# A change to a kernel

A Trainium2 kernel in raw Bass. Each change is traced through the code before it is run; then its result is given, and at the end why.

## The inputs

From the reference program:

~~~python
kernel_name = 'mk_seq_postln_d2_jaxref_r8_5b15f9'
~~~

The reference program's inputs, by name, type and shape:

~~~text
L0_attn_x: float32 [1, 1024, 512]
L0_attn_w_attn: float32 [1536, 512]
L0_attn_w_proj: float32 [512, 512]
L0_attn_adapter_wte: float32 [10, 512]
L0_attn_gating: float32 [1]
L0_ffn_Wq: float32 [64, 512]
L0_ffn_Wr: float32 [48, 64]
L0_ffn_aux_keys: float32 [128, 64]
L0_ffn_aux_values: float32 [128, 512]
L0_ffn_Wvd: float32 [32, 512]
L0_ffn_Wvu: float32 [512, 32]
L0_ffn_Wu1: float32 [128, 512]
L0_ffn_bu1: float32 [128]
L0_ffn_Wu2: float32 [1, 128]
L0_ffn_bu2: float32 [1]
L0_ffn_gate_w1: float32 []
L0_ffn_gate_bias: float32 []
L0_ffn_log_rel: float32 [128]
L1_attn_Wq: float32 [512, 512]
L1_attn_Wk: float32 [512, 128]
L1_attn_Wv: float32 [512, 128]
L1_attn_Wo: float32 [512, 512]
L1_ffn_gate_w: float32 [1376, 512]
L1_ffn_up_w: float32 [1376, 512]
L1_ffn_down_w: float32 [512, 1376]
L1_ffn_gate_scale: float32 []
L1_ffn_up_scale: float32 []
L1_ffn_down_scale: float32 []
~~~

## The kernel

This version passes the check below. Parts that the changes do not touch are left out, as marked.

~~~python
from contextlib import ExitStack
from itertools import accumulate
import numpy as np
import concourse.bass as bass
from concourse import mybir
F32 = mybir.dt.float32
BF16 = mybir.dt.bfloat16
F32R = mybir.dt.float32r
ALU = mybir.AluOpType
ACT = mybir.ActivationFunctionType
AX = mybir.AxisListType.X
P = 128
T, C = 1024, 512
H, D = 32, 16
NT = T // P
KC = C // P
CH = T // 512
R = 4
NG = H // R
KV1 = 8
NPART = 3
# ... lines 22 to 25 left out
ADP = 10
HPT = P // D
AW = HPT * ADP
BOT, RDIM, NSLOT, VB, HU = 64, 48, 128, 32, 128
# ... lines 30 to 34 left out
NPB = 4
NS, NK = 6, 3
M_X, M_XT, M_V, M_O, M_S = 0, 16384, 32768, 49152, 81920
M_P, M_VG, M_W, M_F, M_SMALL, M_ID = 131072, 147456, 155648, 180224, 196608, 207040
# ... lines 39 to 41 left out
def view(arena, offset, dims, dtype=F32, parts=P):
    n = int(np.prod(dims))
    size = 4 if dtype == F32 else 2
    assert offset % 4 == 0 and (n * size) % 4 == 0
    ap = arena[0:parts, offset // 4:offset // 4 + n * size // 4]
    if dtype != F32:
        ap = ap.bitcast(dtype)
    if len(dims) > 1:
        names = "abcd"[:len(dims)]
        ap = ap.rearrange(f"p ({' '.join(names)}) -> p {' '.join(names)}",
                          **{k: int(v) for k, v in zip(names, dims)})
    return ap
class Chain:
    def __init__(self, engine, semaphore):
        self.engine, self.semaphore, self.count = engine, semaphore, 0
    def __call__(self, instruction):
        self.later(instruction)
        self.all()
    def later(self, instruction):
        self.count += 1
        instruction.then_inc(self.semaphore, 1)
    def all(self):
        self.engine.wait_ge(self.semaphore, self.count)
def build(nc, d, out):
    with ExitStack() as stack:
        base = -(-nc.sbuf_base // 32) * 32
        stack.enter_context(nc.sbuf_tensor("fence", [P, MAP_END // 4], F32))
        def at(name, offset, shape, dtype=F32):
            return nc.alloc_sbuf_tensor_at(name, shape, dtype, offset=base + offset)
        x_tok = at("x_tok", M_X, [P, NT, C])
        xT = at("xT", M_XT, [P, KC, T])
        v_tok = at("v_tok", M_V, [P, NT, C])
        arena_o = at("arena_o", M_O, [P, 8192])
# ... lines 75 to 78 left out
        arena_w = at("arena_w", M_W, [P, 6144])
        arena_f = at("arena_f", M_F, [P, 4096])
        small = at("small", M_SMALL, [P, 2600])
        ident = at("ident", M_ID, [P, P])
# ... lines 83 to 85 left out
        wv0_hl = [at(f"wv0_{n}", M_S + 24576 * n + 16384, [P, KC, C], F32R) for n in range(2)]
        x0_hl = [at("x0_h", M_XT, [P, KC, T], F32R), at("x0_l", M_X, [P, KC, T], F32R)]
# ... lines 88 to 90 left out
        wo_hl = [[at(f"wo{n}_h", M_W + 16384, [P, KC, C], F32R),
# ... lines 92 to 94 left out
        psum = stack.enter_context(nc.psum_tensor("psum", [P, 8, 512], F32))
        q_parts = [nc.dram_tensor(f"q_parts{n}", [H, NPART, D, T], BF16, kind="Internal").ap()
                   for n in range(2)]
        k_parts = [nc.dram_tensor(f"k_parts{n}", [NPART, D, h, T], BF16, kind="Internal").ap()
# ... lines 99 to 104 left out
        wvu_b = view(small, 4288, [C], parts=VB)
# ... lines 106 to 110 left out
        bu2, gate_w1, gate_bias, gating, s_gate, s_up, s_down = (scal[:, n:n + 1] for n in range(7))
        ones = view(small, 8932, [P])
        eps = view(small, 9444, [1])
        ad = dict(
            a_rep=view(arena_f, 8192, [KC, AW]),
            ak_bd=view(arena_f, 9472, [KC, AW]),
# ... lines 117 to 123 stand in the diff
        load_and_project(nc, d, 0, dict(
            ad=ad, stacked=stacked,
            x_tok=x_tok, v_tok=v_tok, arena_o=arena_o, arena_p=arena_p, arena_w=arena_w,
            arena_f=arena_f, ident=ident, ident_b=ident_b, maskb=maskb, psum=psum, v_grp=v_grp,
            w_hl=w0_hl, wv_hl=wv0_hl, x_hl=x0_hl, q_parts=q_parts[0], k_parts=k_parts[0], ones=ones, eps=eps,
            small_loads=[
                (wq_b, d["f_wqT"]), (wr_b, d["f_wrT"]), (akey_b, d["f_akeyT"]), (av_b, d["f_avT"]),
                (wvd_b, d["f_wvdT"]), (wvu_b, d["f_wvuT"]), (wu1_b, d["f_wu1T"]),
                (wu2_b, d["f_wu2T"]), (bu1_b, d["f_bu1"]), (logrel_b, d["f_logrel"]),
                *[(scal[:, n:n + 1], d[k]) for n, k in enumerate(
                    ["f_bu2", "f_gate_w1", "f_gate_bias", "gating", "s_gate", "s_up", "s_down"])],
# ... lines 135 to 142 stand in the diff
        finish_attention(nc, 0, d, x_loaded, x_tok, xT, ad["y"], arena_o, arena_s, w1_raw, wo[1],
                         wo_hl[0], yT_hl, ident, eps, psum, None, None)
        lookup(nc, x_tok, xT, arena_o, arena_s, arena_p, w1_raw, w1_hl, x1_hl, ident, ones, eps, psum,
               wq_b, wr_b, akey_b, av_b, wvd_b, wvu_b, wu1_b, wu2_b, bu1_b, logrel_b,
               bu2, gate_w1, gate_bias, wo[1], wo_hl[1])
        att = Phase(nc, "att1", recycle=True)
        stacked = StackedOperands(att, 1, arena_s, q_parts[1], k_parts[1])
        load_and_project(nc, d, 1, dict(
            stacked=stacked,
            x_tok=x_tok, v_tok=v_tok, arena_o=arena_o, arena_p=arena_p, arena_w=arena_w,
            arena_f=arena_f, ident=ident, ident_b=ident_b, maskb=maskb, psum=psum, v_grp=v_grp,
            w_hl=w1_hl, x_hl=x1_hl, q_parts=q_parts[1], k_parts=k_parts[1], ones=ones, eps=eps,
            small_loads=[]))
# ... lines 156 to 160 left out
class Phase:
    def __init__(self, nc, name, recycle=False):
        self.nc, self.name, self.stack, self.sems = nc, name, ExitStack(), []
        self.recycle = recycle
    def __enter__(self):
        return self
    def sem(self, name):
        self.sems.append(self.nc.alloc_semaphore(f"{self.name}_{name}"))
        return self.sems[-1]
    def block(self):
        return self.stack.enter_context(self.nc.Block())
    def __exit__(self, *what):
        self.stack.__exit__(*what)
        if self.recycle and what[0] is None:
            self.nc.clear_and_free_semaphores(self.sems)
            self.nc.all_engine_barrier()
def products(pe, out, lhs, rhs, before=None):
    for k in range(KC):
        if before:
            before(k)
        for n, (i, j) in enumerate(((0, 0), (0, 1), (1, 0))):
            last = pe.matmul(out, lhs[i](k), rhs[j](k), start=k + n == 0, stop=k == KC - 1 and n == 2)
    return last
def load_and_project(nc, d, layer, m):
# ... lines 185 to 191 left out
    q_rot = view(m["arena_o"], 0, [KC, T])
    raw = view(m["arena_o"], 16384, [2, 512])
# ... lines 194 to 196 left out
    psum, v_tok, (wh, wl), (xh, xl) = m["psum"], m["v_tok"], m["w_hl"], m["x_hl"]
# ... lines 198 to 209 left out
    units = units + keys if layer == 0 else keys + sorted(units, key=lambda u: u[1])
    pieces = []
    if layer == 0:
        pieces += [(kind, k, 0) for k in range(KC) for kind in "xw"]
        for kind, n0 in (("x", 512), ("w", C), ("w", 2 * C)):
            pieces += [(kind, k, n0) for k in range(KC)]
    batches = [(n, n + 2) for n in range(0, 2 * KC, 2)] \
        + [(n, n + KC) for n in range(2 * KC, len(pieces), KC)]
    def batch_of(n):
        return next(b for b, (first, end) in enumerate(batches) if first <= n < end)
    def cut_of(piece):
        kind, k, n0 = piece
        if kind == "w" and n0 == 2 * C:
# ... lines 223 to 236 stand in the diff
        return q_rot[:, t, 512 * c:512 * c + 512] if kind == "q" else k_rot[:, n % 2, :]
    with Phase(nc, f"proj{layer}") as ph:
        aux_loaded, tables = ph.sem("aux_loaded"), [ph.sem(f"tables{c}") for c in range(CH)]
        rot_loaded = ph.sem("rot_loaded")
        proj_ready, raw_ready, rot_ready = ph.sem("proj_ready"), ph.sem("raw_ready"), ph.sem("rot_ready")
        cos_ready, sin_ready, sum_ready = ph.sem("cos_ready"), ph.sem("sin_ready"), ph.sem("sum_ready")
        hi_ready, res_ready, mid_ready = ph.sem("hi_ready"), ph.sem("res_ready"), ph.sem("mid_ready")
        lo_ready = ph.sem("lo_ready")
        stored = [ph.sem(f"stored{s}") for s in range(NPB)]
# ... lines 246 to 251 stand in the diff
        @block.sync
        def _(sp):
            def load_tables(c):
                cs = slice(512 * c, 512 * c + 512)
                sp.dma_start(cos[:, cs], d[f"cos{layer}"][:, cs]).then_inc(tables[c], 16)
                sp.dma_start(sin[:, cs], d[f"sin{layer}"][:, cs]).then_inc(tables[c], 16)
            for n, (kind, k, n0) in enumerate(pieces):
# ... lines 259 to 262 left out
                sp.dma_start(cut_of(pieces[n])[0], src[P * k:P * k + P, n0:n0 + 512])\
# ... lines 264 to 268 left out
            if layer == 0:
                sp.dma_start(ad["a_rep"], d["a_repT"].rearrange("(k p) n -> p k n", p=P))\
                    .then_inc(ad_loaded, 16)
                sp.dma_start(ad["hm_k"], d["hm_k"]).then_inc(ad_loaded, 16)
                sp.dma_start(ad["hm_v"], d["hm_v"]).then_inc(ad_loaded, 16)
                n_aux = 0
                for dst, src in ((m["ident"][:, :], d["ident"]),
# ... lines 276 to 279 left out
                    sp.dma_start(dst, src).then_inc(aux_loaded, 16)
                    n_aux += 1
            for n, (kind, t, c) in enumerate(units):
                sp.wait_ge(lo_ready, n + 1)
                for j in range(NPART):
                    hs, cs = slice(HPT * t, HPT * t + HPT), slice(512 * c, 512 * c + 512)
                    sp.dma_start(m["q_parts"][hs, j, :, cs] if kind == "q" else
                                 m["k_parts"][j, :, hs, cs].rearrange("d h t -> h d t"),
                                 part(n, j)).then_inc(stored[n % NPB], 16)
                if layer == 1 and n == 6:
                    for s in range(NPB):
                        sp.wait_ge(stored[s], 16 * NPART)
                    m["stacked"].load_first(sp)
# ... lines 293 to 298 stand in the diff
            def rotate(n):
                pe.wait_ge(raw_ready, n + 1)
                if n == 0:
                    pe.wait_ge(rot_loaded, 16)
                if n >= 2:
# ... lines 304 to 318 stand in the diff
                    pe.wait_ge(cut_l, KC * ((2 if c == 0 else 3) if kind == "q" else 4))
                col = (0 if kind == "q" else C) + P * t
                products(pe, psum[:, n % 2, :],
                         [lambda k, a=a: a[:, k, col:col + P] for a in (wh, wl)],
                         [lambda k, a=a: a[:, k, 512 * c:512 * c + 512] for a in (xh, xl)],
                         (lambda k: pe.wait_ge(cut_l, 2 * k + 2)) if layer == 0 and n == 0 else None)\
# ... lines 325 to 345 stand in the diff
                         [lambda k, a=a: a[:, k, C + nk * P:n_out] for a in (wh, wl)],
                         [lambda k, a=a: a[:, k, 512 * c:512 * c + 512] for a in (xh, xl)])\
                    .then_inc(v_ready, 1)
            for c in range(CH):
                pe.wait_ge(v_copied, c + 1)
                for t in range(4):
                    last = pe.transpose(psum[:, 6 + c, P * t:P * t + P],
                                        v_T[:, c, P * t:P * t + P], m["ident"][:, :])
                last.then_inc(v_ready, 1)
        @block.scalar
        def _(act):
            def high(n):
                act.wait_ge(sum_ready, n + 1)
                if n >= NPB:
                    act.wait_ge(stored[n % NPB], 16 * NPART * (n // NPB))
                act.copy(part(n, 0), rotated(n)).then_inc(hi_ready, 1)
            def mid(n):
                act.wait_ge(res_ready, n + 1)
                act.copy(part(n, 1), t_cos[:, n % 2, :]).then_inc(mid_ready, 1)
            def cut_high(n):
                first, end = batches[batch_of(n)]
                act.wait_ge(arrived[batch_of(n)], 16 * (end - first))
                raw_piece, h, _ = cut_of(pieces[n])
# ... lines 369 to 377 stand in the diff
                if n >= 2:
                    mid(n - 2)
                act.wait_ge(proj_ready, n + 1)
                if n >= 2:
                    act.wait_ge(rot_ready, n - 1)
                    act.wait_ge(cos_ready, n - 1)
# ... lines 384 to 396 stand in the diff
            for c in range(CH if layer == 1 else 0):
                act.wait_ge(v_ready, CH + c + 1)
                act.copy(v_tok[:, 4 * c:4 * c + 4, 0:P],
                         psum[:, 6 + c, :].rearrange("p (t f) -> p t f", f=P)).then_inc(v_copied, 1)
        @block.vector
        def _(dve):
            def low(n):
# ... lines 404 to 409 stand in the diff
                dve.tensor_tensor(lo, raw_piece, h.bitcast(F32), ALU.subtract).then_inc(cut_l, 1)
            for n in range(min(len(pieces), 2 * KC)):
                cut_low(n)
            for n, (kind, t, c) in enumerate(units):
# ... lines 414 to 422 left out
                dve.tensor_tensor(t_cos[:, n % 2, :], raw[:, n % 2, :],
                                  cos[:, 512 * c:512 * c + 512], ALU.mult).then_inc(cos_ready, 1)
                dve.wait_ge(rot_ready, n + 1)
                if n >= 2:
# ... lines 427 to 449 stand in the diff
                pool.memset(m["v_grp"][:, :, :, :, D:VW], 1.0).then_inc(consts, 1)
                pool.memset(m["ones"], 1.0).then_inc(consts, 1)
                pool.memset(m["eps"], EPS).then_inc(consts, 1)
                pool.memset(m["maskb"][:, :], 0.0).then_inc(consts, 1)
                pool.memset(m["ident_b"][:, :], 0.0).then_inc(consts, 1)
                pool.wait_ge(consts, 5)
                pool.affine_select(out=m["maskb"][:, :], in_=m["maskb"][:, :], compare_op=ALU.is_ge,
                                   fill=-BIG, base=0, pattern=[[-1, P]], channel_multiplier=1)\
                    .then_inc(consts, 1)
                pool.affine_select(out=m["ident_b"][:, :], in_=m["ident_b"][:, :],
                                   compare_op=ALU.not_equal, fill=1.0, base=0, pattern=[[-1, P]],
                                   channel_multiplier=1).then_inc(consts, 1)
                pool.wait_ge(consts, 7)
            for n, (kind, t, c) in enumerate(units):
                s = n % 2
                pool.wait_ge(cos_ready, n + 1)
                pool.wait_ge(sin_ready, n + 1)
                if kind == "k" and n >= 2:
                    pool.wait_ge(hi_ready, n - 1)
                pool.tensor_tensor(rotated(n), t_cos[:, s, :], t_sin[:, s, :], ALU.add)\
                    .then_inc(sum_ready, 1)
                pool.wait_ge(sum_ready, n + 1)
# ... lines 472 to 556 stand in the diff
            .then_inc(cut, 1)
class StackedOperands:
    def __init__(self, ph, layer, arena_s, q_parts, k_parts):
# ... lines 560 to 566 left out
    def wait_stored(self, engine):
        for sem, value in self.stored:
            engine.wait_ge(sem, value)
# ... lines 570 to 576 left out
    def load_k(self, sp, g, c, copies=range(6)):
        cs = slice(512 * c, 512 * c + 512)
        dst = self.k[:, g % NK, :].rearrange("p (h t) -> p h t", t=T)
        for kp, rows in enumerate(((0, 1, 2), (3, 4), (5,))):
            heads = self.k_parts[kp, :, self.kr * g:self.kr * g + self.kr, cs]
# ... lines 582 to 589 left out
            for j in rows:
                if j in copies:
                    sp.dma_start(dst[D * j:D * j + D, :, cs], heads).then_inc(self.k_loaded[g % NK][c], 16)
    def load_first(self, sp):
        self.load_q(sp, 0)
        self.load_k(sp, 0, 0)
        self.load_q(sp, 1)
        self.load_k(sp, 0, 1)
def attention(nc, layer, phase, stacked, arena_o, arena_p, arena_x, v_tok, v_grp, ident_b, maskb,
              psum, x_load=None, ad=None, ident=None):
    q_st, k_st, q_loaded, k_loaded, kr = stacked.q, stacked.k, stacked.q_loaded, stacked.k_loaded, stacked.kr
    scale = float(D) ** -0.5
# ... lines 602 to 612 left out
    def pieces(u):
        c = steps[u][0]
        out = []
        for i in range(4):
            for kc in range(c):
                out += [(i, (r,), kc, 512) for r in range(R)]
            heads = [(0, 1), (2, 3)] if i < 2 else [(r,) for r in range(R)]
# ... lines 620 to 638 left out
    blocks = [(u, kt) for u, (c, _) in enumerate(steps) for kt in range(n_tiles[c])]
    def first_column(c, kt):
        return max(0, P * kt - 512 * c)
    with phase as ph, ExitStack() as own:
        mx = own.enter_context(nc.sbuf_tensor(f"mx{layer}", [P, 2, CH, R * 4], F32))
        md = own.enter_context(nc.sbuf_tensor(f"md{layer}", [P, R * 4], F32))
        mst = own.enter_context(nc.sbuf_tensor(f"mst{layer}", [P, 2, NPART, R * 4], BF16))
        mT = own.enter_context(nc.sbuf_tensor(f"mT{layer}", [NPART * R * 4, 2, P], BF16))
        max_loaded = [ph.sem(f"max_loaded{s}") for s in range(NS)]
        qk_ready, qk_taken = ph.sem("qk_ready"), ph.sem("qk_taken")
        max_joined, max_high, max_ready = ph.sem("max_joined"), ph.sem("max_high"), ph.sem("max_ready")
        max_rest, max_mid, rows = ph.sem("max_rest"), ph.sem("max_mid"), ph.sem("rows")
        scores_ready, exp_ready = ph.sem("scores_ready"), ph.sem("exp_ready")
# ... lines 652 to 659 stand in the diff
            if layer == 1:
                stacked.wait_stored(sp)
            stacked.load_q(sp, 2)
            for c in range(CH):
                stacked.load_k(sp, 1, c)
            stacked.load_q(sp, 3)
            stacked.load_q(sp, 4)
            for g in range(-1, NG - 1):
                base = first_exp[CH * g + CH]
                for c in range(CH):
                    for n in range(2 if g + NK < NG else 0):
                        if g >= 0 or c + n:
                            sp.wait_ge(scores_ready, 2 * (base + 4 * c + 2 * n))
                        stacked.load_k(sp, g + NK, c, range(3 * n, 3 * n + 3))
                for u, at in ((CH * g + 1 + NS, 9), (CH * g + CH + NS, 17)):
                    if u < NU:
                        sp.wait_ge(scores_ready, 2 * (base + at))
                        stacked.load_q(sp, u)
                if x_load and g == NG - 3:
                    for t in range(NT):
                        sp.wait_ge(scores_ready, 2 * (base + 2 * t + 2))
                        sp.dma_start(x_load[0][:, t, :], x_load[1][:, t, :]).then_inc(x_load[2], 16)
        @block.tensor
        def _(pe):
            def entry(number, b, what):
# ... lines 685 to 694 left out
                i, heads, kc, width = what
                g, c = divmod(b, CH)
                if number == first_entry[b]:
                    pe.wait_ge(q_loaded[b % NS], 48 * (b // NS + 1))
                    pe.wait_ge(k_loaded[g % NK][c], stacked.k_count * (g // NK + 1))
# ... lines 700 to 711 left out
            def scores(u, kt, p):
# ... lines 713 to 715 left out
                if ad and n == 0:
                    pe.wait_ge(turn_taken, NT)
                    pe.wait_ge(y_copied, NT)
# ... lines 719 to 722 left out
                for t in range(2):
# ... lines 724 to 727 left out
                    pe.matmul(psum[:, 2 * (n % 2) + t, o:512], k_st[0:KM, g % NK, at:at + P],
                                     q_st[0:KM, u % NS, 512 * r + o:512 * r + 512], start=True, stop=True)\
                        .then_inc(scores_ready, 1)
# ... lines 731 to 754 left out
                    issued += 1
            def adapter_turn(n):
                if n >= 2:
# ... lines 758 to 764 stand in the diff
                pe.wait_ge(turn_taken, n + 1)
                if n >= 2:
                    pe.wait_ge(y_copied, n - 1)
                for t in range(KC):
                    last = pe.matmul(psum[:, 2 + n % 2, P * t:P * t + P], ad["pT"][:, n % 2, t, :],
                                     ad["av_bd"][:, t, :], start=True, stop=True)
                last.then_inc(y_ready, 1)
# ... lines 772 to 798 left out
        def _(act):
            def exp(u, b):
# ... lines 801 to 804 left out
                for t in range(2):
                    act.wait_ge(scores_ready, 2 * n + t + 1)
                    act.activation(pr[n % NP_RING][:, t, o:512], psum[:, 2 * (n % 2) + t, o:512],
                                   ACT.Exp, scale=scale).then_inc(exp_ready, 1)
            def copy_o(u):
                c, g = steps[u]
                act.wait_ge(pv_done, first_exp[u + 1])
                act.copy(o_raw[:, g, 512 * c:512 * c + 512], psum[:, 6, :]).then_inc(o_copied, 1)
# ... lines 813 to 816 left out
            for n in range(NT if ad else 0):
                act.wait_ge(turn_ready, n + 1)
                if n >= 2:
                    act.wait_ge(y_ready, n - 1)
                act.copy(ad["pT"][:, n % 2, :, :], psum[0:AW, n % 2, :].rearrange(
                    "p (t q) -> p t q", q=P)).then_inc(turn_taken, 1)
# ... lines 823 to 837 left out
        def _(dve):
# ... lines 839 to 842 left out
            for b in range(NU + 1):
                if b == NU:
                    join_max(b - 1)
                for n, what in enumerate(lists[b]):
# ... lines 847 to 851 left out
                    if what == "T":
# ... lines 853 to 855 left out
                        dve.tensor_copy(mT[:, u % 2, :], psum[0:NPART * R * 4, bank, 0:P // 2].bitcast(BF16)).then_inc(qk_taken, 1)
                        continue
                    i, heads, kc, width = what
# ... lines 859 to 867 left out
        def _(pool):
            def load_v(g):
                if g >= 2:
                    pool.wait_ge(pv_done, first_exp[CH * g - CH])
                pool.tensor_copy(v_grp[:, g % 2, :, 0:kr, 0:D],
                                 v_tok[:, :, vw * g:vw * g + vw]
                                 .rearrange("p t (r f) -> p t r f", f=D)).then_inc(vg_ready, 1)
            def split_max(u):
# ... lines 876 to 885 left out
                pool.tensor_tensor(md[:, :], m, high, ALU.subtract).then_inc(max_rest, 1)
# ... lines 887 to 889 left out
                pool.tensor_tensor(low, md[:, :], mid, ALU.subtract).then_inc(max_ready, 1)
# ... lines 891 to 895 left out
            for u, (c, g) in enumerate(steps):
                for b in range(2 * n_tiles[c]):
                    while split < NU and min(first_entry[split + 1] + 3, first_entry[NU]) \
                            <= issued_by(u, max(0, 2 * b - 4)):
                        split_max(split)
# ... lines 901 to 906 stand in the diff
                    o = first_column(c, b // 2)
                    pool.wait_ge(exp_ready, 2 * n + 2)
                    tri = pr[n % NP_RING][:, :, o:o + P]
# ... lines 910 to 916 left out
def norm_apply(dve, link, dst, src, stats):
    link(dve.reciprocal(stats[:, 8:9], stats[:, 8:9]))
    return dve.tensor_scalar(dst, src, stats[:, 6:7], stats[:, 8:9], ALU.subtract, ALU.mult)
def finish_attention(nc, layer, d, x_loaded, x_tok, xT, y_ad, arena_o, arena_s, w_next, wo_next,
# ... lines 921 to 926 left out
    with Phase(nc, f"fin{layer}") as ph:
        chain_s, next_loaded = ph.sem("chain"), ph.sem("next_loaded")
        oT_ready, y_ready, yT_ready, yT_copied = (ph.sem(n) for n in
# ... lines 930 to 934 left out
        block = ph.block()
        @block.sync
        def _(sp):
            if layer == 1:
                ff.prefetch(sp, d)
            if layer == 0:
                sp.dma_start(w_next, d["w1"].rearrange("(k p) n -> p k n", p=P)).then_inc(next_loaded, 16)
                sp.dma_start(wo_next, d["wo1"].rearrange("(k p) n -> p k n", p=P))\
                    .then_inc(next_loaded, 16)
                sp.wait_ge(next_loaded, 32)
        if layer == 1:
            @block.gpsimd
            def _(pool):
                for i in range(2):
                    ff.cut_high(pool, pool.tensor_copy, i)
                    ff.cut_low(pool, i)
        @block.tensor
        def _(pe):
            for s in range(NT + 4):
                if s < NT:
                    t = s
                    if t >= 2:
                        pe.wait_ge(y_ready, t - 1)
# ... lines 958 to 990 left out
        def _(act):
            for s in range(NT + 4):
                if 0 <= s - 1 < NT:
                    t = s - 1
                    act.wait_ge(yT_ready, t + 1)
                    if t >= 2:
                        act.wait_ge(z_ready, t - 1)
                    act.copy(yT_hl[0][:, t % 2, :, :], psum[:, 4, :].rearrange("p (k q) -> p k q", q=P))\
                        .then_inc(yT_copied, 1)
                if 0 <= s - 2 < NT:
                    t = s - 2
                    act.wait_ge(var_ready, t + 1)
                    norm_root(act, stats[:, t % 2, :], eps).then_inc(dev_ready, 1)
                if 0 <= s - 4 < NT:
                    t = s - 4
                    act.wait_ge(xT_ready, t + 1)
                    dst = xT if layer == 0 else x_hl[0]
                    act.copy(dst[:, :, P * t:P * t + P], psum[:, 6 + t % 2, :].rearrange("p (k q) -> p k q", q=P))\
                        .then_inc(xT_copied, 1)
                    if layer == 1 and t in (3, 5):
                        ff.weigh(act, (t - 3) // 2)
        @block.vector
        def _(dve):
# ... lines 1014 to 1063 left out
def lookup(nc, x_tok, xT, arena_o, arena_s, arena_p, w_raw, w_hl, x_hl, ident, ones, eps, psum,
# ... lines 1065 to 1070 left out
    at = view(arena_o, 16384, [NT, NSLOT])
# ... lines 1072 to 1079 left out
    mxs, sums, _, lv, learned, gate, tmp, tmp2 = n8
# ... lines 1081 to 1087 left out
    with Phase(nc, "lookup") as ph:
# ... lines 1089 to 1093 left out
        shifted, exped, wT_ready, wT_copied = (ph.sem(n) for n in
# ... lines 1095 to 1101 left out
        chain_s, g_in, g_out = ph.sem("chain"), ph.sem("g_in"), ph.sem("g_out")
        row_var, dev_ready = ph.sem("row_var"), ph.sem("dev_ready")
        xT_cut, w_cut, wo_cut = ph.sem("xT_cut"), ph.sem("w_cut"), ph.sem("wo_cut")
        block = ph.block()
        @block.gpsimd
        def _(pool):
            cut_weights(pool, w_cut, w_raw, w_hl)
            cut_weights(pool, wo_cut, wo_raw, wo_hl)
            for t in range(NT):
                pool.wait_ge(xT_copied, 2 * t + 2)
                pool.tensor_tensor(x_hl[1][:, :, P * t:P * t + P], x_T[:, t % 2, :, :],
                                   x_hl[0][:, :, P * t:P * t + P].bitcast(F32), ALU.subtract)\
                    .then_inc(xT_cut, 1)
        @block.tensor
        def _(pe):
# ... lines 1117 to 1176 left out
        def _(act):
# ... lines 1178 to 1202 left out
            for s in range(NT + 3):
                if s < NT:
# ... lines 1205 to 1208 left out
                    act.activation(aux[:, t % 2, :], psum[:, 2 + t % 2, :], ACT.Copy,
                                   scale=gate[:, t:t + 1]).then_inc(aux_ready, 1)
# ... lines 1211 to 1223 left out
        def _(dve):
# ... lines 1225 to 1242 left out
            ps = [psum[:, 2 * n:2 * n + 2, :].rearrange("p b (t n) -> p (b t) n", n=NSLOT) for n in range(2)]
# ... lines 1244 to 1294 left out
        self.raw = at("ff_raw", M_RAW, [P, 2, 2 * KC * P])
# ... lines 1296 to 1340 left out
def swiglu(nc, d, x_tok, x_hl, ff, s_gate, s_up, s_down, ones, eps, psum, out):
    rows = [min(P, INTER - P * i) for i in range(NI)]
    with Phase(nc, "swiglu") as ph:
        chain_s, stored = ph.sem("chain"), ph.sem("stored")
# ... lines 1345 to 1354 left out
        block = ph.block()
        @block.sync
        def _(sp):
            for i in range(2, NI):
                sp.wait_ge(w_low, i - 1)
                ff.load_in(sp, d, i)
                if i == 3:
                    ff.load_out(sp, d)
            for t in range(NT):
                sp.wait_ge(x_ready, t + 1)
                sp.dma_start(out[P * t:P * t + P, :], x_tok[:, t, :]).then_inc(stored, 16)
            sp.wait_ge(stored, 16 * NT)
        @block.tensor
        def _(pe):
# ... lines 1369 to 1379 left out
            for i in range(NI):
# ... lines 1381 to 1383 left out
                for c in range(CH):
# ... lines 1385 to 1387 left out
                    def products(a, b, ks):
                        for u in range(2):
                            for k in ks:
                                col = P * (KC * u + k)
                                last = pe.matmul(psum[0:rows[i], 2 * (n % 3) + u, :],
                                                 ff.w_hl[a][:, i % 2, col:col + rows[i]],
                                                 x_hl[b][:, k, 512 * c:512 * c + 512],
                                                 start=(a, b, k) == (0, 0, 0),
                                                 stop=(a, b, k) == (0, 1, KC - 1))
                        return last
# ... lines 1398 to 1431 left out
        def _(act):
            def high(n):
                act.wait_ge(prod_ready, n + 1)
                src, h, _ = product(n)
# ... lines 1436 to 1449 left out
            for n in range(CH * NI):
# ... lines 1451 to 1454 left out
                act.activation(ff.silu[0:rows[i], n % 2, :], psum[0:rows[i], 2 * (n % 3), :], ACT.Silu,
                               scale=s_gate[0:rows[i], :]).then_inc(silu_ready, 1)
# ... lines 1457 to 1475 left out
        def _(dve):
# ... lines 1477 to 1515 left out
        def _(pool):
            pool.wait_ge(ff.wd_arrived, 32)
            for i in range(NI):
                if i:
                    pool.wait_ge(probed, 2 * i)
                pool.tensor_copy(ff.probe[0:rows[i], :], ff.wd_raw[0:rows[i], i, :]).then_inc(probed, 1)
                pool.wait_ge(probed, 2 * i + 1)
                if i >= 2:
                    pool.wait_ge(out_weighed, i - 1)
                pool.tensor_tensor(ff.probe_low[i % 2][0:rows[i], :], ff.wd_raw[0:rows[i], i, :],
                                   ff.probe[0:rows[i], :].bitcast(F32), ALU.subtract).then_inc(probed, 1)
# ... lines 1527 to 1541 left out
    hm_k = (np.arange(P)[:, None] // D == np.arange(HPT)[None]).astype(np.float32)
    hm_v = (np.arange(HPT * ADP)[:, None] // ADP == np.arange(HPT)[None]).astype(np.float32)
# ... lines 1544 to 1548 left out
    tiles = lambda w: np.ascontiguousarray(w.reshape(KC, P, -1).transpose(1, 0, 2).reshape(P, -1))
# ... lines 1550 to 1581 left out
~~~

## The check

Each version is built for the chip and then run in the instruction-level simulator with its race detector on. The run must end, and the outputs must be finite and agree with the reference within bounds. A version can fail by a data race, a semaphore race, a deadlock, NaN or inf, wrong values, a read of memory that it has not written, or a refusal by the build. The simulator fills memory that was never written with NaN and refuses most reads of bytes that still belong to an earlier tile.

## Change 1, to the kernel above

~~~diff
--- before.py
+++ after.py
@@ -117,7 +117,11 @@
             av_bd=view(arena_f, 10752, [KC, P], parts=AW),
             hm_k=view(arena_f, 12800, [HPT]),
             hm_v=view(arena_f, 12832, [HPT], parts=AW),
-            mx=view(arena_f, 12864, [NT // 2, H]),
+            mx=view(arena_f, 12864, [2, H]),
+            prob=[view(arena_w, 16384 + 2560 * n, [2, H * ADP]) for n in range(3)]
+            + [view(arena_f, 13376, [2, H * ADP])],
+            pT=view(arena_o, 16384 + 10240, [2, KC, P], parts=AW),
+            gating=gating,
             y=view(arena_w, 0, [NT, C]))
         att = Phase(nc, "att0", recycle=True)
         stacked = StackedOperands(att, 0, arena_s, q_parts[0], k_parts[0])
@@ -135,8 +139,7 @@
             ]))
         x_loaded = nc.alloc_semaphore("x_loaded")
         wo = [view(arena_f, 8192 * n, [KC, C]) for n in range(2)]
-        adapter(nc, d, ad, x_loaded, x_tok, v_tok, wv0_hl, x0_hl, arena_o, ident, gating, psum, stacked,
-                wo[0], wo_hl[0])
+        ad["wo"], ad["wo_hl"] = wo[0], wo_hl[0]
         attention(nc, 0, att, stacked, arena_o, arena_p, arena_x, v_tok, v_grp, ident_b, maskb, psum,
                   (x_tok[:, :, :], d["x"].rearrange("(t p) c -> p t c", p=P), x_loaded), ad, ident)
         w1_raw = view(v_tok[:, :, :].rearrange("p t c -> p (t c)"), 0, [KC, C + 2 * P])
@@ -223,14 +226,14 @@
             return [w[:, k, n0:n0 + 512], *[a[:, k, :] for a in m["wv_hl"]]]
         return [a[:, k, n0:n0 + 512] for a in ((x_raw, xh, xl) if kind == "x" else (w, wh, wl))]
     n_units = len(units)
-    v_after = {n_units - 5: 0, n_units - 3: 1, n_units - 2: 3, n_units - 1: 5} if layer == 0 else {}
-    early = sorted(v_after)
     def cuts(n):
         if layer == 1:
             return ()
         if n < 2:
             return 2 * KC + 2 * n, 2 * KC + 2 * n + 1
         return (3 * KC + n - 2,) if 3 * KC + n - 2 < len(pieces) else ()
+    V_TILES = (0, 1, 3, 5, 7, 2, 4, 6)
+    V_FREE = 5
     ad = m["ad"] if layer == 0 else None
     def rotated(n):
         kind, t, c = units[n]
@@ -246,6 +249,8 @@
         if layer == 0:
             consts, cut_h, cut_l = ph.sem("consts"), ph.sem("cut_h"), ph.sem("cut_l")
             ad_loaded, ad_ready, ad_spread = ph.sem("ad_loaded"), ph.sem("ad_ready"), ph.sem("ad_spread")
+            scores_ready, shifted, exped, prob_ready, chain_s = (
+                ph.sem(name) for name in ("scores_ready", "shifted", "exped", "prob_ready", "chain"))
         v_ready, v_copied = ph.sem("v_ready"), ph.sem("v_copied")
         arrived = [ph.sem(f"arrived{n}") for n in range(len(batches) if layer == 0 else 0)]
         block = ph.block()
@@ -293,6 +298,9 @@
             m["stacked"].stored = [(sem, 16 * NPART * len(range(s, n_units, NPB)))
                                    for s, sem in enumerate(stored)]
             if layer == 0:
+                sp.wait_ge(proj_ready, n_units)
+                m["stacked"].wait_stored(sp)
+                m["stacked"].load_first(sp)
                 sp.wait_ge(aux_loaded, 16 * n_aux)
         @block.tensor
         def _(pe):
@@ -304,15 +312,40 @@
                     pe.wait_ge(sin_ready, n - 1)
                 pe.matmul(psum[:, 2 + n % 2, :], rot, raw[:, n % 2, :], start=True, stop=True)\
                     .then_inc(rot_ready, 1)
+            def adapter_keys(t):
+                pe.wait_ge(ad_loaded, 48)
+                for k in range(KC):
+                    last = pe.matmul(psum[:, 6, ADP * t:ADP * t + ADP],
+                                     w[:, k, C + P * t:C + P * t + P], ad["a_rep"][:, k, 0:ADP],
+                                     start=k == 0, stop=k == KC - 1)
+                if t == KC - 1:
+                    last.then_inc(ad_ready, 1)
+            def adapter_rows():
+                pe.wait_ge(cut_l, len(pieces))
+                for k in range(KC):
+                    last = pe.matmul(psum[0:AW, 7, :], ad["a_rep"][:, k, :], w[:, k, 2 * C:3 * C],
+                                     start=k == 0, stop=k == KC - 1)
+                last.then_inc(ad_ready, 1)
+            def adapter_scores(r):
+                if r == 0:
+                    pe.wait_ge(ad_spread, 2)
+                    pe.wait_ge(sum_ready, KC * CH)
+                else:
+                    pe.wait_ge(shifted, r)
+                for i in range(2):
+                    tok = P * (2 * r + i)
+                    for t in range(KC):
+                        last = pe.matmul(psum[:, 6 + i, AW * t:AW * t + AW], q_rot[:, t, tok:tok + P],
+                                         ad["ak_bd"][:, t, :], start=True, stop=True)
+                last.then_inc(scores_ready, 1)
+            def value_tile(i):
+                if i >= 2:
+                    pe.wait_ge(v_copied, i - 1)
+                tok = P * V_TILES[i]
+                products(pe, psum[:, 4 + i % 2, :],
+                         [lambda k, a=a: a[:, k, tok:tok + P] for a in (xh, xl)],
+                         [lambda k, a=a: a[:, k, :] for a in m["wv_hl"]]).then_inc(v_ready, 1)
             for n, (kind, t, c) in enumerate(units):
-                if layer == 0 and n == n_units - 2:
-                    pe.wait_ge(ad_loaded, 48)
-                    pe.wait_ge(cut_l, len(pieces))
-                    for t_k in range(KC):
-                        for k in range(KC):
-                            pe.matmul(psum[:, 6, ADP * t_k:ADP * t_k + ADP],
-                                      w[:, k, C + P * t_k:C + P * t_k + P], ad["a_rep"][:, k, 0:ADP],
-                                      start=k == 0, stop=k == KC - 1)
                 if n >= 2:
                     pe.wait_ge(raw_ready, n - 1)
                 if layer == 0 and n > 0:
@@ -325,21 +358,22 @@
                     .then_inc(proj_ready, 1)
                 if n >= 1:
                     rotate(n - 1)
-                if n in early:
-                    at = early.index(n)
-                    if at >= 2:
-                        pe.wait_ge(v_copied, at - 1)
-                    pe.wait_ge(cut_l, len(pieces))
-                    tile = v_after[n]
-                    products(pe, psum[:, 4 + at % 2, :],
-                             [lambda k, a=a: a[:, k, P * tile:P * tile + P] for a in (xh, xl)],
-                             [lambda k, a=a: a[:, k, :] for a in m["wv_hl"]]).then_inc(v_ready, 1)
+                if layer == 0 and n in (8, 9):
+                    adapter_keys(2 * n - 16)
+                    adapter_keys(2 * n - 15)
+                if layer == 0 and n == 10:
+                    adapter_rows()
+                if layer == 0 and n in (11, 13):
+                    adapter_scores((n - 11) // 2)
+                if layer == 0 and n >= 12:
+                    value_tile(n - 12)
             rotate(n_units - 1)
             if layer == 0:
-                for k in range(KC):
-                    last = pe.matmul(psum[0:AW, 7, :], ad["a_rep"][:, k, :], w[:, k, 2 * C:3 * C],
-                                     start=k == 0, stop=k == KC - 1)
-                last.then_inc(ad_ready, 1)
+                adapter_scores(2)
+                value_tile(4)
+                adapter_scores(3)
+                for i in range(5, NT):
+                    value_tile(i)
                 return
             for c in range(CH):
                 products(pe, psum[:, 4 + c, :],
@@ -369,9 +403,15 @@
                 act.copy(h, raw_piece).then_inc(cut_h, 1)
             for n in range(min(len(pieces), 2 * KC)):
                 cut_high(n)
-            def copy_v(n):
-                act.wait_ge(v_ready, early.index(n) + 1)
-                act.copy(v_tok[:, v_after[n], :], psum[:, 4 + early.index(n) % 2, :]).then_inc(v_copied, 1)
+            def copy_value(i):
+                act.wait_ge(v_ready, i + 1)
+                if i == V_FREE:
+                    for s in (2, 3):
+                        act.wait_ge(stored[s], 16 * NPART * len(range(s, n_units, NPB)))
+                act.copy(v_tok[:, V_TILES[i], :], psum[:, 4 + i % 2, :]).then_inc(v_copied, 1)
+            def adapter_exp(r):
+                act.wait_ge(shifted, r + 1)
+                act.activation(ad["prob"][r], ad["prob"][r], ACT.Exp, scale=float(C) ** -0.5).then_inc(exped, 1)
             for n in range(n_units):
                 for piece in cuts(n):
                     cut_high(piece)
@@ -384,13 +424,20 @@
                 act.copy(raw[:, n % 2, :], psum[:, n % 2, :]).then_inc(raw_ready, 1)
                 if n >= 1:
                     high(n - 1)
-                if n - 1 in early:
-                    copy_v(n - 1)
+                if layer == 0 and n >= 13:
+                    copy_value(n - 13)
+                if layer == 0 and n in (12, 14):
+                    adapter_exp((n - 12) // 2)
             mid(n_units - 2)
             high(n_units - 1)
             mid(n_units - 1)
             if layer == 0:
-                copy_v(n_units - 1)
+                copy_value(3)
+                adapter_exp(2)
+                copy_value(4)
+                adapter_exp(3)
+                for i in range(5, NT):
+                    copy_value(i)
             for c in range(CH if layer == 1 else 0):
                 act.wait_ge(v_ready, c + 1)
                 act.copy(v_T[:, c, :], psum[:, 4 + c, :]).then_inc(v_copied, 1)
@@ -404,6 +451,42 @@
                 dve.wait_ge(mid_ready, n + 1)
                 dve.tensor_tensor(part(n, 2), t_cos[:, n % 2, :], part(n, 1),
                                   ALU.subtract).then_inc(lo_ready, 1)
+            link = Chain(dve, chain_s) if layer == 0 else None
+            def spread_keys():
+                dve.wait_ge(ad_loaded, 48)
+                dve.wait_ge(ad_ready, 1)
+                dve.tensor_tensor(
+                    ad["ak_bd"].rearrange("p t (h a) -> p t h a", a=ADP),
+                    psum[:, 6, 0:KC * ADP].rearrange("p (t o a) -> p t o a", o=1, a=ADP)
+                    .broadcast_to([P, KC, HPT, ADP]),
+                    ad["hm_k"].rearrange("p (t h a) -> p t h a", t=1, a=1)
+                    .broadcast_to([P, KC, HPT, ADP]), ALU.mult).then_inc(ad_spread, 1)
+            def spread_rows():
+                dve.wait_ge(ad_ready, 2)
+                dve.tensor_tensor(
+                    ad["av_bd"].rearrange("p t (h f) -> p t h f", f=D),
+                    psum[0:AW, 7, :].rearrange("p (t h f) -> p t h f", h=HPT, f=D),
+                    ad["hm_v"].rearrange("p (t h f) -> p t h f", t=1, f=1)
+                    .broadcast_to([AW, KC, HPT, D]), ALU.mult).then_inc(ad_spread, 1)
+            def heads(a):
+                return a.rearrange("p t (h a) -> p t h a", a=ADP)
+            def shift_scores(r):
+                dve.wait_ge(scores_ready, r + 1)
+                if r:
+                    dve.wait_ge(prob_ready, r)
+                ps, mx, wide = heads(psum[:, 6:8, 0:H * ADP]), ad["mx"], [P, 2, H, ADP]
+                link(dve.tensor_reduce(mx, ps, AX, ALU.max))
+                dve.tensor_tensor(heads(ad["prob"][r]), ps, mx.rearrange("p t (h o) -> p t h o", o=1)
+                                  .broadcast_to(wide), ALU.subtract).then_inc(shifted, 1)
+            def probabilities(r):
+                dve.wait_ge(exped, r + 1)
+                dve.wait_ge(shifted, r + 1)
+                prob, mx, wide = heads(ad["prob"][r]), ad["mx"], [P, 2, H, ADP]
+                link(dve.tensor_reduce(mx, prob, AX, ALU.add))
+                link(dve.reciprocal(mx, mx))
+                link(dve.tensor_scalar(mx, mx, ad["gating"], None, ALU.mult))
+                dve.tensor_tensor(prob, prob, mx.rearrange("p t (h o) -> p t h o", o=1)
+                                  .broadcast_to(wide), ALU.mult).then_inc(prob_ready, 1)
             def cut_low(n):
                 dve.wait_ge(cut_h, n + 1)
                 raw_piece, h, lo = cut_of(pieces[n])
@@ -427,23 +510,20 @@
                     dve.wait_ge(sum_ready, n - 1)
                 dve.tensor_tensor(t_sin[:, n % 2, :], psum[:, 2 + n % 2, :],
                                   sin[:, 512 * c:512 * c + 512], ALU.mult).then_inc(sin_ready, 1)
+                if layer == 0 and n == 9:
+                    spread_keys()
+                if layer == 0 and n == 10:
+                    spread_rows()
+                if layer == 0 and n in (13, 15):
+                    probabilities((n - 13) // 2)
+                if layer == 0 and n in (11, 13):
+                    shift_scores((n - 11) // 2)
             low(n_units - 2)
             low(n_units - 1)
             if layer == 0:
-                dve.wait_ge(ad_loaded, 48)
-                dve.wait_ge(ad_ready, 1)
-                dve.tensor_tensor(
-                    ad["ak_bd"].rearrange("p t (h a) -> p t h a", a=ADP),
-                    psum[:, 6, 0:KC * ADP].rearrange("p (t o a) -> p t o a", o=1, a=ADP)
-                    .broadcast_to([P, KC, HPT, ADP]),
-                    ad["hm_k"].rearrange("p (t h a) -> p t h a", t=1, a=1)
-                    .broadcast_to([P, KC, HPT, ADP]), ALU.mult).then_inc(ad_spread, 1)
-                dve.tensor_tensor(
-                    ad["av_bd"].rearrange("p t (h f) -> p t h f", f=D),
-                    psum[0:AW, 7, :].rearrange("p (t h f) -> p t h f", h=HPT, f=D),
-                    ad["hm_v"].rearrange("p (t h f) -> p t h f", t=1, f=1)
-                    .broadcast_to([AW, KC, HPT, D]), ALU.mult).then_inc(ad_spread, 1)
-                dve.wait_ge(ad_spread, 2)
+                for r in (2, 3):
+                    shift_scores(r)
+                    probabilities(r)
         @block.gpsimd
         def _(pool):
             if layer == 0:
@@ -472,85 +552,8 @@
                 pool.wait_ge(hi_ready, n + 1)
                 pool.tensor_tensor(t_cos[:, s, :], rotated(n), part(n, 0), ALU.subtract)\
                     .then_inc(res_ready, 1)
-def adapter(nc, d, ad, x_loaded, x_tok, v_tok, wv_hl, x_hl, arena_o, ident, gating, psum, stacked,
-            wo_raw, wo_hl):
-    q_rot = view(arena_o, 0, [KC, T])
-    HT = NT // 2
-    prob = [view(arena_o, 16384 + 5120 * n, [HT, H * ADP]) for n in range(2)]
-    mx = ad["mx"]
-    ad["prob"] = prob
-    ad["pT"] = view(arena_o, 16384 + 10240, [2, KC, P], parts=AW)
-    order = [("scores", 0), ("V", 0), ("V", 1), ("scores", 1), ("V", 2), ("V", 3)]
-    tiles = (7, 2, 4, 6)
-    def heads(a):
-        return a.rearrange("p t (h a) -> p t h a", a=ADP)
-    with Phase(nc, "adapter") as ph:
-        wo_cut = ph.sem("wo_cut")
-        scores_ready, shifted, exped, prob_ready = (ph.sem(n) for n in
-                                                    ("scores_ready", "shifted", "exped", "prob_ready"))
-        turn_ready, turn_taken = ph.sem("turn_ready"), ph.sem("turn_taken")
-        chain_s = ph.sem("chain")
-        block = ph.block()
-        @block.sync
-        def _(sp):
-            stacked.wait_stored(sp)
-            stacked.load_first(sp)
-        @block.gpsimd
-        def _(pool):
-            cut_weights(pool, wo_cut, wo_raw, wo_hl)
-        @block.tensor
-        def _(pe):
-            for what, n in order:
-                if what == "scores":
-                    if n:
-                        pe.wait_ge(shifted, n)
-                    for i in range(HT):
-                        tok = P * (HT * n + i)
-                        for t in range(KC):
-                            last = pe.matmul(psum[:, i, AW * t:AW * t + AW], q_rot[:, t, tok:tok + P],
-                                             ad["ak_bd"][:, t, :], start=True, stop=True)
-                    last.then_inc(scores_ready, 1)
-                    continue
-                if n >= 2:
-                    pe.wait_ge(turn_taken, n - 1)
-                products(pe, psum[:, 4 + n % 2, :],
-                         [lambda k, a=a: a[:, k, P * tiles[n]:P * tiles[n] + P] for a in x_hl],
-                         [lambda k, a=a: a[:, k, :] for a in wv_hl]).then_inc(turn_ready, 1)
-        @block.scalar
-        def _(act):
-            for what, n in order:
-                if what == "V":
-                    act.wait_ge(turn_ready, n + 1)
-                    if n == 1:
-                        stacked.wait_stored(act)
-                    act.copy(v_tok[:, tiles[n], :], psum[:, 4 + n % 2, :]).then_inc(turn_taken, 1)
-                if what == "V" and n in (0, 2):
-                    half = n // 2
-                    act.wait_ge(shifted, half + 1)
-                    act.activation(prob[half], prob[half], ACT.Exp, scale=float(C) ** -0.5)\
-                        .then_inc(exped, 1)
-        @block.vector
-        def _(dve):
-            link = Chain(dve, chain_s)
-            for half in range(2):
-                dve.wait_ge(scores_ready, half + 1)
-                if half:
-                    dve.wait_ge(prob_ready, half)
-                ps = heads(psum[:, 0:HT, 0:H * ADP])
-                wide = [P, HT, H, ADP]
-                prob_h = heads(prob[half])
-                link(dve.tensor_reduce(mx, ps, AX, ALU.max))
-                dve.tensor_tensor(prob_h, ps, mx.rearrange("p t (h o) -> p t h o", o=1)
-                                  .broadcast_to(wide), ALU.subtract).then_inc(shifted, 1)
-                dve.wait_ge(exped, half + 1)
-                dve.wait_ge(shifted, half + 1)
-                link(dve.tensor_reduce(mx, prob_h, AX, ALU.add))
-                link(dve.reciprocal(mx, mx))
-                link(dve.tensor_scalar(mx, mx, gating, None, ALU.mult))
-                dve.tensor_tensor(prob_h, prob_h, mx.rearrange("p t (h o) -> p t h o", o=1)
-                                  .broadcast_to(wide), ALU.mult).then_inc(prob_ready, 1)
-def cut_weights(pool, cut, raw, hl):
-    for k in range(KC):
+def cut_weights(pool, cut, raw, hl, ks=range(KC)):
+    for k in ks:
         pool.tensor_copy(hl[0][:, k, :], raw[:, k, :]).then_inc(cut, 1)
         pool.wait_ge(cut, 2 * k + 1)
         pool.tensor_tensor(hl[1][:, k, :], raw[:, k, :], hl[0][:, k, :].bitcast(F32), ALU.subtract)\
@@ -652,8 +655,8 @@
         masked, pv_done = ph.sem("masked"), ph.sem("pv_done")
         o_copied, vg_ready = ph.sem("o_copied"), ph.sem("vg_ready")
         if ad:
-            turn_ready, turn_taken, y_ready, y_copied = (ph.sem(n) for n in
-                                                         ("turn_ready", "turn_taken", "y_ready", "y_copied"))
+            turn_ready, turn_taken, y_ready, y_copied, wo_cut = (
+                ph.sem(n) for n in ("turn_ready", "turn_taken", "y_ready", "y_copied", "wo_cut"))
         block = ph.block()
         @block.sync
         def _(sp):
@@ -758,7 +761,7 @@
                     pe.wait_ge(turn_taken, n - 1)
                 for t in range(KC):
                     last = pe.transpose(psum[0:AW, n % 2, P * t:P * t + P],
-                                        ad["prob"][n // (NT // 2)][:, n % (NT // 2), AW * t:AW * t + AW],
+                                        ad["prob"][n // 2][:, n % 2, AW * t:AW * t + AW],
                                         ident[:, :])
                 last.then_inc(turn_ready, 1)
             def adapter_values(n):
@@ -901,6 +904,9 @@
                         split += 1
                     if c == 1 and b == 0 and g + 1 < NG:
                         load_v(g + 1)
+                    if ad and c == 1 and b == 1 and 1 <= g <= KC:
+                        pool.wait_ge(y_copied, NT)
+                        cut_weights(pool, wo_cut, ad["wo"], ad["wo_hl"], (g - 1,))
                     if b < 8 * c:
                         continue
                     n = first_exp[u] + b
~~~

### Trace

1. The hunks in order.
- Views: `mx` becomes `[2, H]` at `arena_f` 12864. `prob` is four `[2, 320]` buffers, three at `arena_w` 16384 + 2560n and one at `arena_f` 13376. `pT` keeps its place. `ad["gating"]` is new.
- `adapter(...)` is no longer called. `wo` and `wo_hl` travel in `ad`.
- `v_after` is replaced by `V_TILES` and `V_FREE`.
- Five new semaphores in layer 0 of the projection phase.
- SP: waits on `proj_ready` and the stores, then `load_first`.
- PE: `adapter_keys` (bank 6), `adapter_rows` (bank 7), `adapter_scores` (banks 6, 7), `value_tile` (banks 4, 5).
- ACT: `copy_value`, `adapter_exp`.
- DVE: `spread_keys`, `spread_rows`, `shift_scores`, `probabilities`.
- `cut_weights` gains `ks`. Attention gains `wo_cut`, indexes `prob` by `n // 2`, and Pool cuts `wo` there.

2. Space. `[2, 320]` fp32 is 2560 bytes. Three from 16384 end at 24064, inside the 24576 of `arena_w`. The fourth runs 13376 to 15936, inside 16384. `mx` takes 256 bytes, to 13120. `av_bd` ends at 12800, `hm_k` at 12832, `hm_v` at 12864. These views do not overlap one another. Views on lines 185 to 209 are left out.

3. Do prob[0..2] overwrite raw `w` too early? If `w` fills `arena_w` (4 x 1536 x 4 = 24576 bytes), they do share bytes. Its readers are the cuts, `adapter_keys` and `adapter_rows`. `adapter_rows` waits `cut_l` 20 (`len(pieces)` = 8+4+4+4), and `adapter_scores(0)` follows it on PE. DVE writes prob[0] only after `scores_ready` 1. The Trainium skill's TensorE page says matmuls complete in program order, so the raw reads are over.

4. Are the key weights present at n=8? With 8 q units then 8 k units, n=8 waits `cut_l` KC*4 = 16, which covers pieces 12 to 15, `("w", C)`. `ad_loaded` 48 covers `a_rep`, `hm_k`, `hm_v`. Both present.

5. PE and DVE hand-offs, by hand.
- n=9: PE does product 9, rotate 8, keys 2 and 3, and `ad_ready` = 1. DVE's n=9 turn waits `rot_ready` 10 (PE n=10), then `spread_keys` finds `ad_ready` 1.
- n=10: PE runs rotate 9 and `adapter_rows`, `ad_ready` = 2. DVE n=10 needs `rot_ready` 11, given in PE n=11 before `adapter_scores(0)`. That one waits `ad_spread` 2, which DVE n=10 can then give. `sum_ready` 8 covers all q units.
- n=13: PE waits `shifted` 1, given by DVE n=11 after `rot_ready` 12 from PE n=12. No cycle.
- DVE n=13: `probabilities(0)` needs `exped` 1 from ACT n=12, which needs `shifted` 1. Then `shift_scores(1)` needs `prob_ready` 1 and `scores_ready` 2, both earlier.
- DVE n=15: `probabilities(1)` needs `exped` 2 from ACT n=14, which needs `shifted` 2 from DVE n=13.

6. The tail. PE: rotate 15, scores 2 (`shifted` 2), value 4 (`v_copied` 3, from ACT n=15), scores 3 (`shifted` 3), values 5 to 7. ACT: value 3, exp 2, value 4, exp 3, the rest. DVE: low 14, low 15, shift 2, prob 2, shift 3, prob 3. Low 15 needs `mid_ready` 16, issued by ACT before value 3. Shift 3 needs `scores_ready` 4, after value 4. It runs to the end.

7. PSUM banks. Scores in 6 and 7 wait `ad_spread` 2 before overwriting keys and rows, later rounds wait `shifted`. Banks 4 and 5 wait `v_copied` i-1 from the third tile. No bank is shared unordered.

8. V tile destinations. Tile 7 is copied at i=4 with no store wait; tiles 2, 4, 6 wait only `stored` 2 and 3, each 48*4 = 192. Which slots lie in `v_tok` is in lines left out. By i=4 ACT has passed exp 2, hence `shifted` 3, hence DVE's last `low`; only store DMAs could remain. This stays open on unseen lines.

9. SP's early `load_first`. It targets `arena_s`, which holds `w0_hl` and `wv0_hl`. `proj_ready` 16 ends the readers of `w0_hl`. `wait_stored` covers the DRAM sources, and `.stored` is set just above. The overlap with V products existed in the removed block, with the same destinations. The new wait supplies what the phase boundary gave.

10. `cut_weights` in attention. `ks=(g-1,)` for g = 1..4: k=0 increments to 1, waits 1, then 2; k=3 reaches 7, waits 7, then 8. `wo_hl[0][0]` at `M_W + 16384` covers prob[0..2], but `pool.wait_ge(y_copied, NT)` follows all adapter turns. PE waits the same count before its first score, so Pool is not stuck. The raw bytes `arena_f` 0 to 8192 are not under prob[3].

11. Transposes read `prob[n // 2][:, n % 2, ...]`, tokens n = 2r + i, matching `tok = P * (2 * r + i)`. The index agrees.

12. Operands moved with the removed block: who writes each before its first read? `prob` and `mx` are written by DVE. `ad["gating"]` is `scal[:, 3:4]`, filled by a DMA through `small_loads`. The only printed loop carrying other loads increments `aux_loaded`, and the printed wait is SP's final `sp.wait_ge(aux_loaded, 16 * n_aux)`. Formerly the read came in a later phase, after that wait. Now `probabilities(0)` runs at DVE n=13 in the same block: `link(dve.tensor_scalar(mx, mx, ad["gating"], None, ALU.mult))`.

13. Does any other wait order it? `probabilities` waits `exped` and `shifted`; `shift_scores` waits `scores_ready` and `prob_ready`; `spread_keys` waits `ad_loaded`, whose three DMAs are issued before the aux ones. ACT's `stored` waits concern DMAs issued later on the SP queue. The Trainium skill's DMA page says completion is not FIFO per issuing engine: a store of 8 heads runs on at most 8 engines and says nothing about the gating DMA on the others, so they do not prove the gating DMA complete. The small loads do not wait on `lo_ready` and would usually land long before n=13, so values would likely be right, yet the write and the read have no ordering edge. DVE lines 414 to 422 are left out and could hold a wait on `aux_loaded`, but no printed line does.

14. Weighing. Deadlock, banks, space and indices hold on the printed lines. Step 12's unordered DMA write against the DVE read of `gating` exists on every schedule and would be met at the first `probabilities`. Second is step 8, a store against a V copy. The forecast is a data race report on the gating scalar, with doubt from the unseen lines and from how the detector orders one queue.

Verdict before the run: it fails with a data race (chance of passing: 36 in 100).

### Result

The version failed with a data race.

~~~text
RaceCondition: Single-core race (core 0)
READ(small_59) without proper synchronization with prior op WRITE(small_59) that updates proj0_aux_loaded to 256, but this READ only waited on proj0_aux_loaded >= 0. The prior op is SDMA packets on HWDGE queue of SP (qSPDynamicHW) engines 0,1,2,3,4,5,6,7,8,9,10,11,12,13,14,15 (#43 on engine 0).
Prior Instruction I-127 :  SP DMACopy out=[dt.float32@small_59_set+2229:[[2600, 128], [1, 1]]] in=[dt.float32@in_gating_set:[[1, 128], [1, 1]]] queue=qSPDynamicHW mode=Copy oob_is_err=True cce_op=AluOpType.bypass single_packet=False ant_dge_precooked=True  update:S[proj0_aux_loaded]+=16
Current Instruction I-1024 : DVE TensorScalarPtr wait:S[proj0_chain]>=3 out=[dt.float32@arena_f_58_set+3216:[[4096, 128], [1, 64]]] in=[dt.float32@arena_f_58_set+3216:[[4096, 128], [1, 64]], dt.float32@small_59_set+2229:[[2600, 128], [1, 1]]] op0=AluOpType.mult reverse0=False op1=AluOpType.bypass reverse1=False apply_transpose=False is_tensor_scalar_addr=False is_scalar_tensor_tensor=False is_tensor_tensor_scan=False negate_second_output=False  update:S[proj0_chain]++1
~~~

## Trying a fix

Steps 12 and 13 found it: I-127 writes `small` for `gating`, raising `proj0_aux_loaded` to 256, and I-1024 in `probabilities` never waits on it. Moving that load to `ad_loaded`, total 64, orders it through `spread_keys`; a 256 wait on shared `aux_loaded` could count later DMAs.

~~~diff
--- before.py
+++ after.py
@@ -136,5 +136,6 @@
                 (wu2_b, d["f_wu2T"]), (bu1_b, d["f_bu1"]), (logrel_b, d["f_logrel"]),
                 *[(scal[:, n:n + 1], d[k]) for n, k in enumerate(
-                    ["f_bu2", "f_gate_w1", "f_gate_bias", "gating", "s_gate", "s_up", "s_down"])],
+                    ["f_bu2", "f_gate_w1", "f_gate_bias", "gating", "s_gate", "s_up", "s_down"])
+                  if k != "gating"],
             ]))
         x_loaded = nc.alloc_semaphore("x_loaded")
@@ -277,4 +278,5 @@
                 sp.dma_start(ad["hm_k"], d["hm_k"]).then_inc(ad_loaded, 16)
                 sp.dma_start(ad["hm_v"], d["hm_v"]).then_inc(ad_loaded, 16)
+                sp.dma_start(ad["gating"], d["gating"]).then_inc(ad_loaded, 16)
                 n_aux = 0
                 for dst, src in ((m["ident"][:, :], d["ident"]),
@@ -314,5 +316,5 @@
                     .then_inc(rot_ready, 1)
             def adapter_keys(t):
-                pe.wait_ge(ad_loaded, 48)
+                pe.wait_ge(ad_loaded, 64)
                 for k in range(KC):
                     last = pe.matmul(psum[:, 6, ADP * t:ADP * t + ADP],
@@ -454,5 +456,5 @@
             link = Chain(dve, chain_s) if layer == 0 else None
             def spread_keys():
-                dve.wait_ge(ad_loaded, 48)
+                dve.wait_ge(ad_loaded, 64)
                 dve.wait_ge(ad_ready, 1)
                 dve.tensor_tensor(
~~~

Four DMAs now raise `ad_loaded` to exactly 64, and DVE waits for all of them at n=9, before the first `gating` read at n=13. The filter keeps the column numbers, and `n_aux` falls by one with its own loop. The new risk is a left-out `ad_loaded` wait of 48. A larger one is a hidden race, such as a store against a V copy. A pass is more likely than not. Chance of passing: 72 in 100.

The patched version passed the check.

The pass shows that, with this load ordered, the check finds no further fault; the patched version was not run on a chip. The patch cures the fault: the waits in `adapter_keys` and `spread_keys` now count all four DMAs. It gives up little: PE also waits for the gating load, which it never reads. A full-count wait on `aux_loaded` in `probabilities` would also serve, at the price of waiting for every small load.

## Why change 1 failed

A DMA's data may be read after a wait, on the reading engine or ordered before its read, that cannot be met without the DMA's full completion increment, and in this kernel nothing else ordered this read; with several DMAs in flight on one semaphore, none of them issued behind a wait for another, that is the count which all of them together reach. The rule comes from the message and the Trainium skill's DMA page. Before the change the read stood in the later `adapter` phase, behind SP's closing `sp.wait_ge(aux_loaded, 16 * n_aux)`. A chip has no ordering here either: a late load would give a stale gating factor, though the load is issued early, so harm would be rare (not run).

The trace in hindsight. The forecast was right. Steps 12 and 13 decided it by asking who writes `ad["gating"]` and whether a DVE wait covers it. The message settles the doubt about the left-out DVE lines: none supplies a wait on `aux_loaded` before this read. Step 8 rested on left-out lines; the patched version keeps those copies unchanged and passes the simulator, which says nothing about a chip. Steps 2, 3 and 9 also leaned on unseen views.

To carry over. When work moves from a later phase into the block that issues its loads, check each scalar or small operand it reads for a wait on that load's semaphore, on the reading engine or on another engine whose wait is ordered before the read; a wait on another engine at the block's end no longer covers it.
